# A change to a kernel

A Trainium2 kernel in Tile. Each change is traced through the code before it is run; then its result is given, and at the end why.

## The inputs

From the reference program:

~~~python
kernel_name = 'mk_seq_postln_d1_jaxref_r8_3449e5'
~~~

The reference program's inputs, by name, type and shape:

~~~text
L0_attn_x: float32 [2, 1024, 256]
L0_attn_Wq: float32 [256, 256]
L0_attn_Wk: float32 [256, 64]
L0_attn_Wv: float32 [256, 64]
L0_attn_Wo: float32 [256, 256]
L0_ffn_router_w: float32 [8, 256]
L0_ffn_gate_up_proj: float32 [8, 256, 1024]
L0_ffn_down_proj: float32 [8, 512, 256]
L0_ffn_shared_gate_w: float32 [256, 512]
L0_ffn_shared_up_w: float32 [256, 512]
L0_ffn_shared_down_w: float32 [512, 256]
~~~

## The kernel

This version passes the check below. Parts that the changes do not touch are left out, as marked.

~~~python
from contextlib import ExitStack
import concourse.bass as bass
import concourse.tile as tile
from concourse import mybir
from concourse.bass import ts
from concourse.masks import make_identity
from concourse._compat import with_exitstack
F32 = mybir.dt.float32
I32 = mybir.dt.int32
AF = mybir.ActivationFunctionType
ALU = mybir.AluOpType
AX = mybir.AxisListType
PSUM = bass.MemoryType.PSUM
P = 128
N_HEAD = 16
N_KV = 4
REP = N_HEAD // N_KV
HD = 16
PAD = 32
ROW_POS = 0
ROW_MAX = 1
ROW_HEAD = 16
EPS = 1e-5
MASKED = -3.0e38
def alibi_slopes():
    start = 2.0 ** (-(2.0 ** (-(4 - 3))))
    return [start * start**i for i in range(N_KV)]
@with_exitstack
def attn_moe_postln_kernel(
# ... lines 30 to 43 left out
):
    nc = tc.nc
    B, T, C = x.shape
    E, _, F2 = gate_up.shape
    FF = F2 // 2
    KC = C // P
    FC = FF // P
    QT = T // P
    NTT = B * QT
    TB = 512
    TPB = TB // P
    HALF = N_KV // 2
    NS = NTT + E - 1
    ROW = C + 4
# ... lines 58 to 60 left out
    const = ctx.enter_context(tc.tile_pool(name="const", bufs=1))
    stat = ctx.enter_context(tc.tile_pool(name="stat", bufs=4))
    attn_scope = ExitStack()
    acon = attn_scope.enter_context(tc.tile_pool(name="acon", bufs=1))
    xs = const.tile([P, NTT, C], F32, tag="xs", name="xs")
    wq_raw = acon.tile([P, KC, C], F32, tag="wq_raw", name="wq_raw")
    wk_raw = acon.tile([P, KC, N_KV * HD], F32, tag="wk_raw", name="wk_raw")
    wv_sb = acon.tile([P, KC, N_KV * HD], F32, tag="wv", name="wv_sb")
    wo_sb = acon.tile([P, KC, C], F32, tag="wo", name="wo_sb")
    rw_raw = acon.tile([E, C], F32, tag="rw_raw", name="rw_raw")
# ... lines 71 to 78 left out
    sh_gu = const.tile([P, KC, F2], F32, tag="sh_gu", name="sh_gu")
    sh_d = const.tile([P, FC, C], F32, tag="sh_d", name="sh_d")
# ... lines 81 to 83 left out
    ident = const.tile([P, P], F32, tag="ident", name="ident")
    make_identity(nc, ident)
    neg_half = const.tile([P, 1], F32, tag="neg_half", name="neg_half")
    nc.gpsimd.memset(neg_half, -0.5)
    wq_pad = acon.tile([P, KC, REP, N_KV, PAD], F32, tag="wq_pad", name="wq_pad")
    wk_pad = acon.tile([P, KC, N_KV, PAD], F32, tag="wk_pad", name="wk_pad")
# ... lines 90 to 104 left out
    rowsel = acon.tile([P, 2], F32, tag="rowsel", name="rowsel")
    qbias = acon.tile([P, 1], F32, tag="qbias", name="qbias")
    slopes = acon.tile([P, N_KV], F32, tag="slopes", name="slopes")
# ... lines 108 to 114 left out
    kaug = acon.tile([P, T], F32, tag="kaug", name="kaug")
    nc.gpsimd.iota(
        kaug, [[1, T]], base=0, channel_multiplier=0, allow_small_or_imprecise_dtypes=True
    )
    nc.vector.tensor_scalar(kaug, kaug, rowsel[:, 0:1], rowsel[:, 1:2], ALU.mult, ALU.add)
    mnegs = []
    for i in range(2):
        m = acon.tile([P, REP, N_KV, PAD], F32, tag=f"mneg{i}", name=f"mneg{i}")
        nc.gpsimd.memset(m, 0.0)
        mnegs.append(m)
    vs = []
    for b in range(B):
        v = acon.tile([P, QT, N_KV, PAD], F32, tag=f"v{b}", name=f"v_{b}")
# ... lines 128 to 130 left out
    iota_e = const.tile([P, E], F32, tag="iota_e", name="iota_e")
# ... lines 132 to 134 left out
    x1T = const.tile([P, KC, NTT * P], F32, tag="x1T", name="x1T")
    rwT = acon.tile([P, KC, E], F32, tag="rwT", name="rwT")
    logits = const.tile([P, NTT, E], F32, tag="logits", name="logits")
    slot_x = tc.dram_tile([NS * P, ROW], F32, name="slot_x")
    slot_z = tc.dram_tile([NS * P, C], F32, name="slot_z")
    empty = acon.tile([P, ROW], F32, tag="empty", name="empty")
# ... lines 141 to 150 left out
    def layernorm(t):
        st = stat.tile([P, nc.vector.BN_STATS_DIM], F32, tag="bn", name="bn")
        mv = stat.tile([P, nc.vector.BN_AGGR_DIM], F32, tag="mv", name="mv")
        rstd = stat.tile([P, 1], F32, tag="rstd", name="rstd")
        nc.vector.bn_stats(st, t)
        nc.vector.bn_aggr(mv, st)
        nc.vector.tensor_scalar_add(rstd, mv[:, 1:2], EPS)
        nc.gpsimd.tensor_tensor(rstd, rstd, neg_half, ALU.pow)
        nc.vector.tensor_scalar(t, t, mv[:, 0:1], rstd, ALU.subtract, ALU.mult)
    with (
        tc.tile_pool(name="xT", bufs=1) as xTp,
        tc.tile_pool(name="qk", bufs=2) as qkp,
        tc.tile_pool(name="probT", bufs=4) as ptp,
        tc.tile_pool(name="rowmax", bufs=2) as mp,
        tc.tile_pool(name="y", bufs=2) as yp,
        tc.tile_pool(name="ps_st", bufs=3, space=PSUM) as ps_st,
        tc.tile_pool(name="ps_y", bufs=1, space=PSUM) as ps_y,
        tc.tile_pool(name="ps_m", bufs=1, space=PSUM) as ps_m,
        tc.manual_schedule(engines={mybir.EngineType.PE}),
    ):
        rps = ps_m.tile([P, KC, E], F32, tag="m", name="rps")
        for c in range(KC):
            nc.tensor.transpose(rps[:, c, :], rw_raw[:, ts(c, P)], ident[:E, :E])
        nc.vector.tensor_copy(rwT, rps)
        qT, kT, xT = {}, {}, {}
        def do_xT(b, i):
            if i == 0:
                xT[b] = xTp.tile([P, KC, T], F32, tag="xT", name=f"xT_{b}")
            for c in range(KC):
                tp = ps_m.tile([P, 4, P], F32, tag="m", name="xtp")
                for j in range(4):
                    nc.tensor.transpose(tp[:, j, :], xs[:, b * QT + i + j, ts(c, P)], ident)
                nc.scalar.copy(xT[b][:, c, i * P : (i + 4) * P], tp.rearrange("p a b -> p (a b)"))
                yield
        def project(dst, b, w, i):
            for c in range(KC):
                nc.tensor.matmul(
                    dst,
                    lhsT=w(c),
                    rhs=xT[b][:, c, i : i + 512],
                    start=(c == 0),
                    stop=(c == KC - 1),
                )
        def do_k(b, i):
            if i == 0:
                kT[b] = qkp.tile([P, T], F32, tag="kT", name=f"kT_{b}")
                qT[b] = qkp.tile([P, REP, T], F32, tag="qT", name=f"qT_{b}")
            pj = ps_m.tile([P, 512], F32, tag="m", name="kpj")
            project(pj, b, lambda c: wk_pad[:, c].rearrange("p g d -> p (g d)"), i)
            nc.vector.tensor_add(kT[b][:, i : i + 512], pj, kaug[:, i : i + 512])
            yield
        def do_q(b, i, wide):
            if wide:
                for r in range(0, REP, 2):
                    pj = ps_st.tile([P, 2, 512], F32, tag="st", name="qpj")
                    for j in range(2):
                        project(
                            pj[:, j],
                            b,
                            lambda c, r=r + j: wq_pad[:, c, r].rearrange("p g d -> p (g d)"),
                            i,
                        )
                    nc.scalar.activation(
                        qT[b][:, r : r + 2, i : i + 512], pj, AF.Identity, bias=qbias
                    )
                    yield
            else:
                for r in range(REP):
                    pj = ps_m.tile([P, 512], F32, tag="m", name="qpj")
                    project(
                        pj, b, lambda c, r=r: wq_pad[:, c, r].rearrange("p g d -> p (g d)"), i
                    )
                    nc.scalar.activation(
                        qT[b][:, r, i : i + 512], pj, AF.Identity, bias=qbias
                    )
                    yield
        def do_v(b, i):
            pv = ps_m.tile([P, 4, N_KV, HD], F32, tag="m", name="pv")
            for j in range(4):
                for c in range(KC):
                    nc.tensor.matmul(
                        pv[:, j].rearrange("p g d -> p (g d)"),
                        lhsT=xT[b][:, c, ts(i + j, P)],
                        rhs=wv_sb[:, c, :],
                        start=(c == 0),
                        stop=(c == KC - 1),
                    )
            nc.vector.tensor_copy(vs[b][:, i : i + 4, :, 0:HD], pv)
            yield
        def projections(b, i, wide=False):
            yield from do_xT(b, i)
            yield from do_k(b, i * P)
            yield from do_q(b, i * P, wide)
            yield from do_v(b, i)
        def s_units(b, qt):
            units = [(0, REP, qt, 1)]
            done = 0
            while done < qt:
                n = 4 if qt - done >= 4 else 2 if qt - done >= 2 else 1
                units += [(r, 4 // n, done, n) for r in range(0, REP, 4 // n)]
                done += n
            return [(b, qt, k, *u) for k, u in enumerate(units)]
        rowmax, parts = {}, {}
        def start_s(unit, h):
            b, qt, k, r0, nr, key, n = unit
            if k == 0 and (b, qt) not in rowmax:
                rowmax[b, qt] = (
                    mp.tile([P, N_KV, REP, P], F32, tag="diag", name="diag"),
                    mp.tile([P, N_KV, REP, 4], F32, tag="past", name="past"),
                )
                parts[b, qt] = {qt: 0}
            parts[b, qt].setdefault(key, len(parts[b, qt]))
            sp = ps_st.tile([P, HALF, 512], F32, tag="st", name="s_ps")
            mms = []
            for r in range(nr):
                for j in range(HALF):
                    rows = slice((h * HALF + j) * PAD, (h * HALF + j + 1) * PAD)
                    mms.append(
                        lambda r=r, j=j, rows=rows: nc.tensor.matmul(
                            sp[:, j, r * n * P : (r + 1) * n * P],
                            lhsT=qT[b][rows, r0 + r, ts(qt, P)],
                            rhs=kT[b][rows, key * P : (key + n) * P],
                            start=True,
                            stop=True,
                        )
                    )
            return sp, mms
        def end_s(unit, h, sp, last):
            b, qt, k, r0, nr, key, n = unit
            diag, past = rowmax[b, qt]
            gs = slice(h * HALF, (h + 1) * HALF)
            if k:
                nc.vector.tensor_reduce(
                    past[:, gs, r0 : r0 + nr, parts[b, qt][key]],
                    sp.rearrange("p j (r k) -> p j r k", r=nr),
                    AX.X,
                    ALU.max,
                    negate=True,
                )
            else:
                nc.scalar.copy(diag[:, gs].rearrange("p g r k -> p g (r k)"), sp)
                if last:
                    nc.gpsimd.affine_select(
                        out=diag,
                        in_=diag,
                        pattern=[[0, REP * N_KV], [-1, P]],
                        compare_op=ALU.is_ge,
                        fill=MASKED,
                        base=0,
                        channel_multiplier=1,
                    )
                    nc.vector.tensor_reduce(
                        past[:, :, :, 0], diag, AX.X, ALU.max, negate=True
                    )
        qS = {}
        def spread_maxima(b, qt):
            past = rowmax.pop((b, qt))[1]
            mneg = mnegs[qt % 2]
            nc.vector.tensor_reduce(
                mneg[:, :, :, ROW_MAX].rearrange("p r g -> p g r"),
                past[:, :, :, : len(parts[b, qt])],
                AX.X,
                ALU.min,
            )
            mT = ps_m.tile([P, REP, P], F32, tag="m", name="mT")
            for r in range(REP):
                nc.tensor.transpose(mT[:, r, :], mneg[:, r].rearrange("p g d -> p (g d)"), ident)
            q = mp.tile([P, REP, P], F32, tag="qS", name="qS")
            nc.vector.tensor_add(q, qT[b][:, :, ts(qt, P)], mT)
            qS[b, qt] = q
        probs, yTs = {}, {}
        def start_t(b, qt, kt, h):
            tp = ps_st.tile([P, HALF, 512], F32, tag="st", name="t_ps")
            mms = []
            for j in range(HALF):
                rows = slice((h * HALF + j) * PAD, (h * HALF + j + 1) * PAD)
                mms.append(
                    lambda j=j, rows=rows: nc.tensor.matmul(
                        tp[:, j, :],
                        lhsT=kT[b][rows, ts(kt, P)],
                        rhs=qS[b, qt][rows].rearrange("p r q -> p (r q)"),
                        start=True,
                        stop=True,
                    )
                )
            return tp, mms
        def end_t(b, qt, kt, h, tp):
            if (b, qt, kt) not in probs:
                if kt == qt:
                    p = ptp.tile([P, N_KV, 512], F32, tag="pD", name="pD", bufs=2)
                else:
                    p = ptp.tile([P, N_KV, 512], F32, tag="pT", name="pT")
                probs[b, qt, kt] = p
            p = probs[b, qt, kt][:, h * HALF : (h + 1) * HALF, :]
            if kt == qt:
                nc.scalar.copy(p, tp)
                nc.gpsimd.affine_select(
                    out=p,
                    in_=p,
                    pattern=[[0, HALF * REP], [1, P]],
                    compare_op=ALU.is_ge,
                    fill=MASKED,
                    base=0,
                    channel_multiplier=-1,
                )
                nc.scalar.activation(p, p, AF.Exp)
            else:
                nc.scalar.activation(p, tp, AF.Exp)
        def product(b, qt, kt, start, stop):
            p = probs.pop((b, qt, kt))
            if start:
                yTs[b, qt] = ps_y.tile([P, 512], F32, tag="y", name="yT")
            for g in range(N_KV):
                nc.tensor.matmul(
                    yTs[b, qt][g * PAD : (g + 1) * PAD],
                    lhsT=vs[b][:, kt, g, :],
                    rhs=p[:, g, :],
                    start=start,
                    stop=stop,
                )
        def finish(b, qt):
            tt = b * QT + qt
            y_raw = yp.tile([P, REP, P], F32, tag="y_raw", name="y_raw")
            y_n = yp.tile([P, N_KV, REP, HD], F32, tag="y_n", name="y_n")
            y_nT = yp.tile([P, KC, P], F32, tag="y_nT", name="y_nT")
            nc.scalar.copy(y_raw.rearrange("p r q -> p (r q)"), yTs.pop((b, qt)))
            yield
            yq = ps_m.tile([P, REP, N_KV, PAD], F32, tag="m", name="yq")
            for r in range(REP):
                nc.tensor.transpose(yq[:, r].rearrange("p g d -> p (g d)"), y_raw[:, r, :], ident)
            rs = stat.tile([P, REP, N_KV], F32, tag="rs", name="rs")
            nc.vector.reciprocal(rs, yq[:, :, :, HD])
            nc.vector.tensor_mul(
                y_n.rearrange("p g r d -> p r g d"),
                yq[:, :, :, 0:HD],
                rs.unsqueeze(3).broadcast_to([P, REP, N_KV, HD]),
            )
            yield
            tp = ps_m.tile([P, KC, P], F32, tag="m", name="ytp")
            for c in range(KC):
                nc.tensor.transpose(
                    tp[:, c, :], y_n.rearrange("p g r d -> p (g r d)")[:, ts(c, P)], ident
                )
            nc.scalar.copy(y_nT, tp)
            yield
            o_ps = ps_m.tile([P, C], F32, tag="m", name="o_ps")
            for c in range(KC):
                nc.tensor.matmul(
                    o_ps, lhsT=y_nT[:, c, :], rhs=wo_sb[:, c, :], start=(c == 0), stop=(c == KC - 1)
                )
            nc.vector.tensor_add(xs[:, tt, :], xs[:, tt, :], o_ps)
            layernorm(xs[:, tt, :])
            yield
            yield
            tp = ps_m.tile([P, KC, P], F32, tag="m", name="x1tp")
            for c in range(KC):
                nc.tensor.transpose(tp[:, c, :], xs[:, tt, ts(c, P)], ident)
            nc.scalar.copy(x1T[:, :, ts(tt, P)], tp)
            yield
            lg = ps_m.tile([P, E], F32, tag="m", name="lg")
            for c in range(KC):
                nc.tensor.matmul(
                    lg,
                    lhsT=x1T[:, c, ts(tt, P)],
                    rhs=rwT[:, c, :],
                    start=(c == 0),
                    stop=(c == KC - 1),
                )
            nc.vector.tensor_copy(logits[:, tt, :], lg)
            yield
        order = [(0, qt) for qt in range(QT)] + [(1, qt) for qt in reversed(range(QT))]
        steps, first = [], {}
        for b, qt in order:
            first[b, qt] = len(steps)
            steps += [(b, qt, kt) for kt in [qt, *range(qt)]]
        queue = [(u, first[b, qt] - 2) for b, qt in order for u in s_units(b, qt)]
        def run(*bursts):
            bursts = [list(m) for m in bursts]
            while any(bursts):
                for m in bursts:
                    for mm in m[:HALF]:
                        mm()
                    del m[:HALF]
        def s_alone():
            unit, _ = queue.pop(0)
            sps = [start_s(unit, h) for h in range(2)]
            run(*[m for _, m in sps])
            for h in range(2):
                end_s(unit, h, sps[h][0], h == 1)
        def drain(pieces, n):
            for _ in range(n):
                next(pieces, None)
        for _ in projections(0, 0, wide=True):
            pass
        later_half = projections(0, 4)
        s_alone()
        while queue[0][1] < 0:
            drain(later_half, 2)
            s_alone()
        spread_maxima(*order[0])
        fill = (p for i in (0, 4) for p in projections(1, i))
        products, posts = [], []
        def next_product():
            args, _ = products.pop(0)
            product(*args)
            if args[4]:
                posts.append(finish(*args[:2]))
        def next_posts():
            for p in list(posts):
                if next(p, posts) is posts:
                    posts.remove(p)
        def between(n, nxt):
            for _ in range(2):
                if products and products[0][1] <= n:
                    next_product()
            if nxt and n + 1 == first[nxt]:
                spread_maxima(*nxt)
            elif n >= 2:
                next(fill, None)
        for n, (b, qt, kt) in enumerate(steps):
            k = order.index((b, qt))
            nxt = order[k + 1] if k + 1 < len(order) else None
            want = 0
            for i, (_, due) in enumerate(queue):
                want = max(want, -(-(i + 1) // max(1, due - n + 1)))
            unit = queue.pop(0)[0] if queue else None
            want -= 1
            if unit:
                for h in range(2):
                    s = start_s(unit, 1 - h)
                    t = start_t(b, qt, kt, h)
                    run(s[1], t[1])
                    end_s(unit, 1 - h, s[0], h == 1)
                    end_t(b, qt, kt, h, t[0])
                    if h == 0:
                        between(n, nxt)
            else:
                ts_ = [start_t(b, qt, kt, h) for h in range(2)]
                run(*[m for _, m in ts_])
                for h in range(2):
                    end_t(b, qt, kt, h, ts_[h][0])
                between(n, nxt)
            while want > 0:
                s_alone()
                want -= 1
            next_posts()
            if n < 2:
                drain(later_half, 2)
            if kt != qt:
                products.append(((b, qt, kt, kt == 0, False), n + 1))
            if n + 1 == first.get(nxt, len(steps)):
                products.append(((b, qt, qt, qt == 0, True), n + 2 if qt == 0 else n + 1))
        while products or posts:
            if products:
                next_product()
            next_posts()
    attn_scope.close()
    with (
        tc.tile_pool(name="wgu", bufs=1) as wgup,
        tc.tile_pool(name="route", bufs=1) as rp,
        tc.tile_pool(name="h", bufs=2) as hp,
        tc.tile_pool(name="act", bufs=2) as actp,
        tc.tile_pool(name="slot", bufs=4) as slp,
        tc.tile_pool(name="ps_gu", bufs=2, space=PSUM) as ps_gu,
        tc.tile_pool(name="ps_d", bufs=2, space=PSUM) as ps_d,
        tc.tile_pool(name="ps_t", bufs=1, space=PSUM) as ps_t,
        tc.manual_schedule(engines={mybir.EngineType.PE}),
    ):
        wgu = wgup.tile([P, E, KC, F2], F32, tag="wgu", name="wgu")
        wd = wgup.tile([P, E, FC, C], F32, tag="wd", name="wd")
# ... lines 521 to 524 left out
        ones = rp.tile([P, P], F32, tag="ones", name="ones")
        nc.gpsimd.memset(ones, 1.0)
        before = rp.tile([P, P], F32, tag="before", name="before")
# ... lines 528 to 536 left out
        same_e = rp.tile([P, E], F32, tag="same_e", name="same_e")
# ... lines 538 to 540 left out
        earlier = rp.tile([P, NTT, E], F32, tag="earlier", name="earlier")
# ... lines 542 to 550 left out
        upto = rp.tile([P, E, E], F32, tag="upto", name="upto")
# ... lines 552 to 561 left out
        starts = rp.tile([P, NTT], F32, tag="starts", name="starts")
# ... lines 563 to 565 left out
        number = rp.tile([P, NS], F32, tag="number", name="number")
# ... lines 567 to 570 left out
        top = rp.tile([P, NTT], F32, tag="top", name="top")
        nc.vector.tensor_reduce(top, logits, AX.X, ALU.max)
        hot = rp.tile(full, F32, tag="hot", name="hot")
# ... lines 574 to 576 left out
        first_e = rp.tile([P, NTT], F32, tag="first_e", name="first_e")
        nc.vector.tensor_reduce(first_e, hot, AX.X, ALU.min)
        nc.vector.tensor_tensor(hot, hot, first_e.unsqueeze(2).broadcast_to(full), ALU.is_equal)
        sig = rp.tile([P, NTT], F32, tag="sig", name="sig")
        nc.scalar.activation(sig, top, AF.Sigmoid)
        xe = rp.tile([P, NTT, ROW], F32, tag="xe", name="xe")
# ... lines 583 to 589 left out
        slots = rp.tile([P, NTT], I32, tag="slots", name="slots")
        tile_e = rp.tile([P, NS], I32, tag="tile_e", name="tile_e")
        total = rp.tile([P, P], F32, tag="total", name="total")
        hot2 = hot.rearrange("p t e -> p (t e)")
        def count():
            tot = ps_t.tile([P, FC, P], F32, tag="t", name="tot")
            nc.tensor.matmul(tot[:, 0, 0:1], lhsT=hot2, rhs=ones[:, 0:1], start=True, stop=True)
            nc.vector.tensor_scalar_mul(total, ones, tot[:, 0, 0:1])
        def place():
            rank = ps_t.tile([P, FC, P], F32, tag="t", name="rank")
# ... lines 600 to 608 left out
            many = rp.tile([P, E, NTT], F32, tag="many", name="many")
            tiles = rp.tile([P, E], F32, tag="tiles", name="tiles")
            ends = rp.tile([P, E], F32, tag="ends", name="ends")
            base = rp.tile([P, E], F32, tag="base", name="base")
            pairs = rp.tile([P, E, E], F32, tag="pairs", name="pairs")
            n_e = rp.tile([P, E], F32, tag="n_e", name="n_e")
# ... lines 615 to 627 left out
            place_f = rp.tile(full, F32, tag="place_f", name="place_f")
            slot_f = rp.tile([P, NTT], F32, tag="slot_f", name="slot_f")
# ... lines 630 to 637 left out
            past_e = rp.tile([P, NS, E], F32, tag="past_e", name="past_e")
            tile_f = rp.tile([P, NS], F32, tag="tile_f", name="tile_f")
# ... lines 640 to 648 left out
            nc.vector.tensor_copy(tile_e, tile_f)
        def scatter(to, rows, index, last, group):
            inst = nc.gpsimd.indirect_dma_start(
                out=to,
                out_offset=bass.IndirectOffsetOnAxis(ap=index, axis=0),
                in_=rows,
                in_offset=None,
                bounds_check=last,
                oob_is_err=False,
            )
            tc.declare_no_dep(inst.ins, group=group, reason="rows differ")
            tc.add_to_no_dep_group(group, inst.ins)
        def shared(tb):
            xin = x1T[:, :, ts(tb, TB)]
            h = hp.tile([P, FC, TB], F32, tag="h", name="h")
            for f in range(FC):
                gp = ps_gu.tile([P, TB], F32, tag="g", name="gp")
                up = ps_gu.tile([P, TB], F32, tag="u", name="up")
# ... lines 667 to 675 left out
                sg = actp.tile([P, TB], F32, tag="sg", name="sg")
# ... lines 677 to 679 left out
        def shared_down(tb, h):
            for i in range(TPB):
                dp = ps_d.tile([P, C], F32, tag="d", name="dp")
# ... lines 683 to 693 left out
        def fetch(i):
            row = slp.tile([P, ROW], F32, tag="row", name="row")
            nc.sync.dma_start(out=row, in_=slot_x[ts(i, P), :])
            return row
        def fetch_z(i):
            z = slp.tile([P, C], F32, tag="z", name="z")
            nc.sync.dma_start(out=z, in_=slot_z[ts(i, P), :])
            return z
        def turn(row):
            tp = ps_t.tile([P, FC, P], F32, tag="t", name="xtp")
            for c in range(KC):
                nc.tensor.transpose(tp[:, c, :], row[:, ts(c, P)], ident)
            xT = slp.tile([P, KC, P], F32, tag="xT", name="slot_xT")
            nc.scalar.copy(xT, tp[:, :KC, :])
            return xT
        def gate_and_up(xT, e):
            gp = ps_gu.tile([P, FF], F32, tag="g", name="gp")
            up = ps_gu.tile([P, FF], F32, tag="u", name="up")
# ... lines 712 to 720 left out
            sg = actp.tile([P, FF], F32, tag="sg", name="sg")
            nc.scalar.activation(sg, gp, AF.Silu)
            h = slp.tile([P, FF], F32, tag="slot_h", name="slot_h", bufs=2)
            nc.vector.tensor_mul(h, sg, up)
            return h
        def turn_h(h):
            tp = ps_t.tile([P, FC, P], F32, tag="t", name="htp")
            for f in range(FC):
                nc.tensor.transpose(tp[:, f, :], h[:, ts(f, P)], ident)
            hT = slp.tile([P, FC, P], F32, tag="hT", name="slot_hT", bufs=2)
            nc.scalar.copy(hT, tp)
            return hT
        def down_and_norm(row, z, hT, e):
            dp = ps_d.tile([P, C], F32, tag="d", name="dp")
# ... lines 735 to 743 left out
            layernorm(z)
# ... lines 745 to 751 left out
        def expert_of(i):
            return nc.values_load(
                tile_e[0:1, i : i + 1],
                engines=(mybir.EngineType.PE,),
                min_val=0,
                max_val=E - 1,
                skip_runtime_bounds_check_because="a count of at most E, bounded by E - 1",
            )
# ... lines 760 to 789 left out
_INS = [
# ... lines 791 to 802 left out
_OUTS = [((2, 1024, 256), "float32")]
def kernel(**inputs):
# ... lines 805 to 810 left out
    arrays, args = {}, []
    for name in _INS:
        a = _np.ascontiguousarray(inputs[name])
        arrays[f"in_{name}_dram"] = a
        args.append(
            nc.dram_tensor(
# ... lines 817 to 819 left out
    for i, (shape, dtype) in enumerate(_OUTS):
        dt = _mybir.dt.from_np(_np.dtype(dtype))
        args.append(nc.dram_tensor(f"out_{i}_dram", shape, dt, kind="ExternalOutput").ap())
# ... lines 823 to 828 left out
~~~

## The check

Each version is built for the chip and then run in the instruction-level simulator with its race detector on. The run must end, and the outputs must be finite and agree with the reference within bounds. A version can fail by a data race, a semaphore race, a deadlock, NaN or inf, wrong values, a read of memory that it has not written, or a refusal by the build. The simulator fills memory that was never written with NaN and refuses most reads of bytes that still belong to an earlier tile. Tile gives a tile its slot at its first write; tiles of one tag take their slots in the order in which the code first writes them, while other ready work may be reordered; a deadlock over slots is found when the kernel is built. The race detector takes semaphore waits and drains, with what follows from them, as order. Queue order serves between TensorE's matmuls and transposes, except in the row-tile case below; on another engine it does not order a compute instruction's write after an earlier compute instruction's read, whatever the distance. It also counts as data races, when nothing orders them, two engines on one PSUM bank and 32-partition quadrant, reads included; two matmuls from different row tiles of one tiling mode into one bank and quadrant; and two Pool instructions in which different Q7 cores both read or both write the same 16 partitions, the cores being counted from each operand's start partition. A wait on an engine's compute instruction covers its earlier compute instructions. Most reads of SBUF or PSUM bytes last written under another tensor's name are refused, padding included.

## Change 1, to the kernel above

~~~diff
--- before.py
+++ after.py
@@ -22,6 +22,13 @@
 ROW_HEAD = 16
 EPS = 1e-5
 MASKED = -3.0e38
+LEAD = 10
+MANUAL = {
+    mybir.EngineType.PE,
+    mybir.EngineType.DVE,
+    mybir.EngineType.Activation,
+    mybir.EngineType.Pool,
+}
 def alibi_slopes():
     start = 2.0 ** (-(2.0 ** (-(4 - 3))))
     return [start * start**i for i in range(N_KV)]
@@ -156,7 +163,9 @@
         nc.vector.bn_aggr(mv, st)
         nc.vector.tensor_scalar_add(rstd, mv[:, 1:2], EPS)
         nc.gpsimd.tensor_tensor(rstd, rstd, neg_half, ALU.pow)
-        nc.vector.tensor_scalar(t, t, mv[:, 0:1], rstd, ALU.subtract, ALU.mult)
+        return lambda: nc.vector.tensor_scalar(
+            t, t, mv[:, 0:1], rstd, ALU.subtract, ALU.mult
+        )
     with (
         tc.tile_pool(name="xT", bufs=1) as xTp,
         tc.tile_pool(name="qk", bufs=2) as qkp,
@@ -166,67 +175,42 @@
         tc.tile_pool(name="ps_st", bufs=3, space=PSUM) as ps_st,
         tc.tile_pool(name="ps_y", bufs=1, space=PSUM) as ps_y,
         tc.tile_pool(name="ps_m", bufs=1, space=PSUM) as ps_m,
-        tc.manual_schedule(engines={mybir.EngineType.PE}),
+        tc.manual_schedule(engines=MANUAL),
     ):
-        rps = ps_m.tile([P, KC, E], F32, tag="m", name="rps")
-        for c in range(KC):
-            nc.tensor.transpose(rps[:, c, :], rw_raw[:, ts(c, P)], ident[:E, :E])
-        nc.vector.tensor_copy(rwT, rps)
         qT, kT, xT = {}, {}, {}
-        def do_xT(b, i):
-            if i == 0:
+        def pj_tile(name):
+            return ps_m.tile([P, 512], F32, tag="m", name=name)
+        def turn_x(b, c, i):
+            if b not in xT:
                 xT[b] = xTp.tile([P, KC, T], F32, tag="xT", name=f"xT_{b}")
-            for c in range(KC):
-                tp = ps_m.tile([P, 4, P], F32, tag="m", name="xtp")
-                for j in range(4):
-                    nc.tensor.transpose(tp[:, j, :], xs[:, b * QT + i + j, ts(c, P)], ident)
-                nc.scalar.copy(xT[b][:, c, i * P : (i + 4) * P], tp.rearrange("p a b -> p (a b)"))
-                yield
-        def project(dst, b, w, i):
+                kT[b] = qkp.tile([P, T], F32, tag="kT", name=f"kT_{b}")
+                qT[b] = qkp.tile([P, REP, T], F32, tag="qT", name=f"qT_{b}")
+            tp = pj_tile("xtp")
+            for j in range(4):
+                nc.tensor.transpose(tp[:, ts(j, P)], xs[:, b * QT + i + j, ts(c, P)], ident)
+            nc.scalar.copy(xT[b][:, c, i * P : (i + 4) * P], tp)
+        def project(dst, b, w, cols):
             for c in range(KC):
                 nc.tensor.matmul(
-                    dst,
-                    lhsT=w(c),
-                    rhs=xT[b][:, c, i : i + 512],
-                    start=(c == 0),
-                    stop=(c == KC - 1),
-                )
-        def do_k(b, i):
-            if i == 0:
-                kT[b] = qkp.tile([P, T], F32, tag="kT", name=f"kT_{b}")
-                qT[b] = qkp.tile([P, REP, T], F32, tag="qT", name=f"qT_{b}")
-            pj = ps_m.tile([P, 512], F32, tag="m", name="kpj")
-            project(pj, b, lambda c: wk_pad[:, c].rearrange("p g d -> p (g d)"), i)
-            nc.vector.tensor_add(kT[b][:, i : i + 512], pj, kaug[:, i : i + 512])
-            yield
-        def do_q(b, i, wide):
-            if wide:
-                for r in range(0, REP, 2):
-                    pj = ps_st.tile([P, 2, 512], F32, tag="st", name="qpj")
-                    for j in range(2):
-                        project(
-                            pj[:, j],
-                            b,
-                            lambda c, r=r + j: wq_pad[:, c, r].rearrange("p g d -> p (g d)"),
-                            i,
-                        )
-                    nc.scalar.activation(
-                        qT[b][:, r : r + 2, i : i + 512], pj, AF.Identity, bias=qbias
-                    )
-                    yield
-            else:
-                for r in range(REP):
-                    pj = ps_m.tile([P, 512], F32, tag="m", name="qpj")
-                    project(
-                        pj, b, lambda c, r=r: wq_pad[:, c, r].rearrange("p g d -> p (g d)"), i
-                    )
-                    nc.scalar.activation(
-                        qT[b][:, r, i : i + 512], pj, AF.Identity, bias=qbias
-                    )
-                    yield
-        def do_v(b, i):
-            pv = ps_m.tile([P, 4, N_KV, HD], F32, tag="m", name="pv")
-            for j in range(4):
+                    dst, lhsT=w(c), rhs=xT[b][:, c, cols], start=(c == 0), stop=(c == KC - 1)
+                )
+        def wq_of(r):
+            return lambda c: wq_pad[:, c, r].rearrange("p g d -> p (g d)")
+        def wk_of(c):
+            return wk_pad[:, c].rearrange("p g d -> p (g d)")
+        def do_k(b, i, n):
+            cols = slice(i * P, (i + n) * P)
+            pj = pj_tile("kpj")[:, : n * P]
+            project(pj, b, wk_of, cols)
+            nc.vector.tensor_add(kT[b][:, cols], pj, kaug[:, cols])
+        def do_q(b, r, i, n):
+            cols = slice(i * P, (i + n) * P)
+            pj = pj_tile("qpj")[:, : n * P]
+            project(pj, b, wq_of(r), cols)
+            nc.scalar.activation(qT[b][:, r, cols], pj, AF.Identity, bias=qbias)
+        def do_v(b, i, n):
+            pv = pj_tile("pv")[:, : n * N_KV * HD].rearrange("p (j g d) -> p j g d", j=n, d=HD)
+            for j in range(n):
                 for c in range(KC):
                     nc.tensor.matmul(
                         pv[:, j].rearrange("p g d -> p (g d)"),
@@ -235,13 +219,35 @@
                         start=(c == 0),
                         stop=(c == KC - 1),
                     )
-            nc.vector.tensor_copy(vs[b][:, i : i + 4, :, 0:HD], pv)
-            yield
-        def projections(b, i, wide=False):
-            yield from do_xT(b, i)
-            yield from do_k(b, i * P)
-            yield from do_q(b, i * P, wide)
-            yield from do_v(b, i)
+            nc.vector.tensor_copy(vs[b][:, i : i + n, :, 0:HD], pv)
+        def projections(b, i):
+            for c in range(KC):
+                yield 2, lambda c=c: turn_x(b, c, i)
+            for j in (0, 2):
+                yield 4, lambda j=j: do_k(b, i + j, 2)
+            for j in (0, 2):
+                for r in range(REP):
+                    yield 4, lambda r=r, j=j: do_q(b, r, i + j, 2)
+            for j in (0, 2):
+                yield 4, lambda j=j: do_v(b, i + j, 2)
+        def first_projections():
+            b, cols = 0, slice(0, 512)
+            xT[b] = xTp.tile([P, KC, T], F32, tag="xT", name=f"xT_{b}")
+            kT[b] = qkp.tile([P, T], F32, tag="kT", name=f"kT_{b}")
+            qT[b] = qkp.tile([P, REP, T], F32, tag="qT", name=f"qT_{b}")
+            tp = ps_st.tile([P, KC, 512], F32, tag="st", name="xtp0")
+            for c in range(KC):
+                for j in range(4):
+                    nc.tensor.transpose(tp[:, c, ts(j, P)], xs[:, j, ts(c, P)], ident)
+            nc.scalar.copy(xT[b][:, 0, cols], tp[:, 0])
+            nc.vector.tensor_copy(xT[b][:, 1, cols], tp[:, 1])
+            do_k(b, 0, 4)
+            for r in range(0, REP, 2):
+                pj = ps_st.tile([P, 2, 512], F32, tag="st", name="qpj0")
+                for j in range(2):
+                    project(pj[:, j], b, wq_of(r + j), cols)
+                    nc.scalar.activation(qT[b][:, r + j, cols], pj[:, j], AF.Identity, bias=qbias)
+            do_v(b, 0, 4)
         def s_units(b, qt):
             units = [(0, REP, qt, 1)]
             done = 0
@@ -249,14 +255,14 @@
                 n = 4 if qt - done >= 4 else 2 if qt - done >= 2 else 1
                 units += [(r, 4 // n, done, n) for r in range(0, REP, 4 // n)]
                 done += n
-            return [(b, qt, k, *u) for k, u in enumerate(units)]
+            return [(b, qt, *u) for u in units]
         rowmax, parts = {}, {}
         def start_s(unit, h):
-            b, qt, k, r0, nr, key, n = unit
-            if k == 0 and (b, qt) not in rowmax:
+            b, qt, r0, nr, key, n = unit
+            if (b, qt) not in rowmax:
                 rowmax[b, qt] = (
                     mp.tile([P, N_KV, REP, P], F32, tag="diag", name="diag"),
-                    mp.tile([P, N_KV, REP, 4], F32, tag="past", name="past"),
+                    mp.tile([P, N_KV, REP, 4], F32, tag="past", name="past", bufs=6),
                 )
                 parts[b, qt] = {qt: 0}
             parts[b, qt].setdefault(key, len(parts[b, qt]))
@@ -276,10 +282,10 @@
                     )
             return sp, mms
         def end_s(unit, h, sp, last):
-            b, qt, k, r0, nr, key, n = unit
+            b, qt, r0, nr, key, n = unit
             diag, past = rowmax[b, qt]
             gs = slice(h * HALF, (h + 1) * HALF)
-            if k:
+            if key != qt:
                 nc.vector.tensor_reduce(
                     past[:, gs, r0 : r0 + nr, parts[b, qt][key]],
                     sp.rearrange("p j (r k) -> p j r k", r=nr),
@@ -287,34 +293,41 @@
                     ALU.max,
                     negate=True,
                 )
-            else:
-                nc.scalar.copy(diag[:, gs].rearrange("p g r k -> p g (r k)"), sp)
-                if last:
-                    nc.gpsimd.affine_select(
-                        out=diag,
-                        in_=diag,
-                        pattern=[[0, REP * N_KV], [-1, P]],
-                        compare_op=ALU.is_ge,
-                        fill=MASKED,
-                        base=0,
-                        channel_multiplier=1,
-                    )
-                    nc.vector.tensor_reduce(
-                        past[:, :, :, 0], diag, AX.X, ALU.max, negate=True
+                return
+            nc.scalar.copy(diag[:, gs].rearrange("p g r k -> p g (r k)"), sp)
+            if last:
+                nc.gpsimd.affine_select(
+                    out=diag,
+                    in_=diag,
+                    pattern=[[0, REP * N_KV], [-1, P]],
+                    compare_op=ALU.is_ge,
+                    fill=MASKED,
+                    base=0,
+                    channel_multiplier=1,
+                )
+                for k in range(2):
+                    ks = slice(k * HALF, (k + 1) * HALF)
+                    at(
+                        slot + 2 + k,
+                        lambda ks=ks: nc.vector.tensor_reduce(
+                            past[:, ks, :, 0], diag[:, ks], AX.X, ALU.max, negate=True
+                        ),
                     )
         qS = {}
-        def spread_maxima(b, qt):
+        def join_maxima(b, qt):
             past = rowmax.pop((b, qt))[1]
-            mneg = mnegs[qt % 2]
             nc.vector.tensor_reduce(
-                mneg[:, :, :, ROW_MAX].rearrange("p r g -> p g r"),
+                mnegs[qt % 2][:, :, :, ROW_MAX].rearrange("p r g -> p g r"),
                 past[:, :, :, : len(parts[b, qt])],
                 AX.X,
                 ALU.min,
             )
+        def spread_maxima(b, qt):
             mT = ps_m.tile([P, REP, P], F32, tag="m", name="mT")
             for r in range(REP):
-                nc.tensor.transpose(mT[:, r, :], mneg[:, r].rearrange("p g d -> p (g d)"), ident)
+                nc.tensor.transpose(
+                    mT[:, r, :], mnegs[qt % 2][:, r].rearrange("p g d -> p (g d)"), ident
+                )
             q = mp.tile([P, REP, P], F32, tag="qS", name="qS")
             nc.vector.tensor_add(q, qT[b][:, :, ts(qt, P)], mT)
             qS[b, qt] = q
@@ -342,20 +355,20 @@
                     p = ptp.tile([P, N_KV, 512], F32, tag="pT", name="pT")
                 probs[b, qt, kt] = p
             p = probs[b, qt, kt][:, h * HALF : (h + 1) * HALF, :]
-            if kt == qt:
-                nc.scalar.copy(p, tp)
-                nc.gpsimd.affine_select(
-                    out=p,
-                    in_=p,
-                    pattern=[[0, HALF * REP], [1, P]],
-                    compare_op=ALU.is_ge,
-                    fill=MASKED,
-                    base=0,
-                    channel_multiplier=-1,
-                )
-                nc.scalar.activation(p, p, AF.Exp)
-            else:
+            if kt != qt:
                 nc.scalar.activation(p, tp, AF.Exp)
+                return
+            nc.scalar.copy(p, tp)
+            nc.gpsimd.affine_select(
+                out=p,
+                in_=p,
+                pattern=[[0, HALF * REP], [1, P]],
+                compare_op=ALU.is_ge,
+                fill=MASKED,
+                base=0,
+                channel_multiplier=-1,
+            )
+            at(slot + 1, lambda: nc.scalar.activation(p, p, AF.Exp))
         def product(b, qt, kt, start, stop):
             p = probs.pop((b, qt, kt))
             if start:
@@ -368,13 +381,16 @@
                     start=start,
                     stop=stop,
                 )
+            if stop:
+                posts.append([slot + 1, finish(b, qt)])
+                posts[-1].append(next(posts[-1][1]))
         def finish(b, qt):
             tt = b * QT + qt
             y_raw = yp.tile([P, REP, P], F32, tag="y_raw", name="y_raw")
             y_n = yp.tile([P, N_KV, REP, HD], F32, tag="y_n", name="y_n")
             y_nT = yp.tile([P, KC, P], F32, tag="y_nT", name="y_nT")
             nc.scalar.copy(y_raw.rearrange("p r q -> p (r q)"), yTs.pop((b, qt)))
-            yield
+            yield 2, 1
             yq = ps_m.tile([P, REP, N_KV, PAD], F32, tag="m", name="yq")
             for r in range(REP):
                 nc.tensor.transpose(yq[:, r].rearrange("p g d -> p (g d)"), y_raw[:, r, :], ident)
@@ -385,28 +401,27 @@
                 yq[:, :, :, 0:HD],
                 rs.unsqueeze(3).broadcast_to([P, REP, N_KV, HD]),
             )
-            yield
+            yield 1, 1
             tp = ps_m.tile([P, KC, P], F32, tag="m", name="ytp")
             for c in range(KC):
                 nc.tensor.transpose(
                     tp[:, c, :], y_n.rearrange("p g r d -> p (g r d)")[:, ts(c, P)], ident
                 )
             nc.scalar.copy(y_nT, tp)
-            yield
+            yield 4, 1
             o_ps = ps_m.tile([P, C], F32, tag="m", name="o_ps")
             for c in range(KC):
                 nc.tensor.matmul(
                     o_ps, lhsT=y_nT[:, c, :], rhs=wo_sb[:, c, :], start=(c == 0), stop=(c == KC - 1)
                 )
             nc.vector.tensor_add(xs[:, tt, :], xs[:, tt, :], o_ps)
-            layernorm(xs[:, tt, :])
-            yield
-            yield
+            at(slot + 2, layernorm(xs[:, tt, :]))
+            yield 1, 4
             tp = ps_m.tile([P, KC, P], F32, tag="m", name="x1tp")
             for c in range(KC):
                 nc.tensor.transpose(tp[:, c, :], xs[:, tt, ts(c, P)], ident)
             nc.scalar.copy(x1T[:, :, ts(tt, P)], tp)
-            yield
+            yield 2, 1
             lg = ps_m.tile([P, E], F32, tag="m", name="lg")
             for c in range(KC):
                 nc.tensor.matmul(
@@ -417,13 +432,16 @@
                     stop=(c == KC - 1),
                 )
             nc.vector.tensor_copy(logits[:, tt, :], lg)
-            yield
         order = [(0, qt) for qt in range(QT)] + [(1, qt) for qt in reversed(range(QT))]
         steps, first = [], {}
         for b, qt in order:
             first[b, qt] = len(steps)
             steps += [(b, qt, kt) for kt in [qt, *range(qt)]]
-        queue = [(u, first[b, qt] - 2) for b, qt in order for u in s_units(b, qt)]
+        s_queue = [u for b, qt in order for u in s_units(b, qt)]
+        slot = 0
+        deferred, posts, products = [], [], []
+        def at(when, what):
+            deferred.append((when, what))
         def run(*bursts):
             bursts = [list(m) for m in bursts]
             while any(bursts):
@@ -431,79 +449,81 @@
                     for mm in m[:HALF]:
                         mm()
                     del m[:HALF]
-        def s_alone():
-            unit, _ = queue.pop(0)
+        def after_burst():
+            for d in [d for d in deferred if d[0] <= slot]:
+                deferred.remove(d)
+                d[1]()
+        def pieces(room):
+            if fill and len(fill) * due > total * (due - slot):
+                room -= fill[0][0] + 2
+                fill.pop(0)[1]()
+            while room > 0:
+                for p in posts:
+                    if p[0] <= slot and p[2][0] <= room:
+                        room -= p[2][0] + 2
+                        p[2] = next(p[1], None)
+                        if p[2] is None:
+                            posts.remove(p)
+                        else:
+                            p[0] = slot + p[2][1]
+                        break
+                else:
+                    if not fill or fill[0][0] > room:
+                        return
+                    room -= fill[0][0] + 2
+                    fill.pop(0)[1]()
+        def gap(room):
+            nonlocal slot
+            after_burst()
+            if products and products[0][0] <= slot:
+                product(*products.pop(0)[1])
+                room -= 4
+            for k in order:
+                if slot == 2 * first[k] - 3:
+                    join_maxima(*k)
+                if slot == 2 * first[k] - 2:
+                    spread_maxima(*k)
+                    room -= 4
+            pieces(room)
+            slot += 1
+        first_projections()
+        rps = ps_m.tile([P, KC, E], F32, tag="m", name="rps")
+        for c in range(KC):
+            nc.tensor.transpose(rps[:, c, :], rw_raw[:, ts(c, P)], ident[:E, :E])
+        nc.vector.tensor_copy(rwT, rps)
+        fill = list(projections(0, 4))
+        total, due = len(fill), 0
+        slot = -LEAD
+        for _ in range(LEAD):
+            unit = s_queue.pop(0)
             sps = [start_s(unit, h) for h in range(2)]
             run(*[m for _, m in sps])
             for h in range(2):
                 end_s(unit, h, sps[h][0], h == 1)
-        def drain(pieces, n):
-            for _ in range(n):
-                next(pieces, None)
-        for _ in projections(0, 0, wide=True):
-            pass
-        later_half = projections(0, 4)
-        s_alone()
-        while queue[0][1] < 0:
-            drain(later_half, 2)
-            s_alone()
-        spread_maxima(*order[0])
-        fill = (p for i in (0, 4) for p in projections(1, i))
-        products, posts = [], []
-        def next_product():
-            args, _ = products.pop(0)
-            product(*args)
-            if args[4]:
-                posts.append(finish(*args[:2]))
-        def next_posts():
-            for p in list(posts):
-                if next(p, posts) is posts:
-                    posts.remove(p)
-        def between(n, nxt):
-            for _ in range(2):
-                if products and products[0][1] <= n:
-                    next_product()
-            if nxt and n + 1 == first[nxt]:
-                spread_maxima(*nxt)
-            elif n >= 2:
-                next(fill, None)
+            gap(7)
+        for _, piece in fill:
+            piece()
+        fill = [p for i in (0, 4) for p in projections(1, i)]
+        total, due = len(fill), 2 * (first[order[QT]] - LEAD) - 2
         for n, (b, qt, kt) in enumerate(steps):
-            k = order.index((b, qt))
-            nxt = order[k + 1] if k + 1 < len(order) else None
-            want = 0
-            for i, (_, due) in enumerate(queue):
-                want = max(want, -(-(i + 1) // max(1, due - n + 1)))
-            unit = queue.pop(0)[0] if queue else None
-            want -= 1
-            if unit:
-                for h in range(2):
-                    s = start_s(unit, 1 - h)
-                    t = start_t(b, qt, kt, h)
-                    run(s[1], t[1])
+            unit = s_queue.pop(0) if s_queue else None
+            for h in range(2):
+                t = start_t(b, qt, kt, h)
+                s = start_s(unit, 1 - h) if unit else (None, [])
+                run(t[1], s[1])
+                end_t(b, qt, kt, h, t[0])
+                if unit:
                     end_s(unit, 1 - h, s[0], h == 1)
-                    end_t(b, qt, kt, h, t[0])
-                    if h == 0:
-                        between(n, nxt)
-            else:
-                ts_ = [start_t(b, qt, kt, h) for h in range(2)]
-                run(*[m for _, m in ts_])
-                for h in range(2):
-                    end_t(b, qt, kt, h, ts_[h][0])
-                between(n, nxt)
-            while want > 0:
-                s_alone()
-                want -= 1
-            next_posts()
-            if n < 2:
-                drain(later_half, 2)
-            if kt != qt:
-                products.append(((b, qt, kt, kt == 0, False), n + 1))
-            if n + 1 == first.get(nxt, len(steps)):
-                products.append(((b, qt, qt, qt == 0, True), n + 2 if qt == 0 else n + 1))
+                if h == 1:
+                    if kt != qt:
+                        products.append((2 * n + 2, (b, qt, kt, kt == 0, False)))
+                    if n + 1 == len(steps) or steps[n + 1][:2] != (b, qt):
+                        ready = max(2 * n + 2, 2 * first[b, qt] + 4)
+                        products.append((ready, (b, qt, qt, qt == 0, True)))
+                gap(6)
         while products or posts:
-            if products:
-                next_product()
-            next_posts()
+            gap(6)
+        after_burst()
     attn_scope.close()
     with (
         tc.tile_pool(name="wgu", bufs=1) as wgup,
@@ -741,7 +761,7 @@
                     stop=(f == FC - 1),
                 )
             nc.vector.tensor_add(z, z, dp)
-            layernorm(z)
+            layernorm(z)()
             scatter(
                 out.flatten_outer_dims(),
                 z,
~~~

### Trace

1. Hunks in order.
- `LEAD = 10`; `MANUAL` puts DVE, Activation and Pool under `manual_schedule` with PE.
- `layernorm` returns its last op as a lambda; `mv` and `rstd` (`stat`, 4 slots) live longer.
- `rps` moves behind `first_projections`; `pj_tile` (tag "m", 1 slot); `turn_x` becomes a piece, and `do_k`, `do_q`, `do_v` become pieces two tiles wide.
- `projections` yields (cost, piece); `first_projections` uses "st" tiles `[P,2,512]`.
- Units lose `k`; "past" gets 6 slots, "diag" keeps 2.
- `end_s` defers the diagonal reduces to `slot+2` and `slot+3`; `join_maxima` is split off.
- `end_t` defers the diagonal Exp to `slot+1`.
- `product` starts `finish`; yields carry (cost, delay).
- New driver: `gap`, `pieces`, `due`.
- `layernorm(z)()` in the second phase.

2. Sizes. T=1024, C=256, B=2, so QT=8, KC=2, 72 steps. For batch 0, `first` is 0, 1, 3, 6, 10, 15, 21, 28; `first[1,7]` = 36, then 44, 51, 57, 62, 66, 69, 71. Units per qt: 1, 2, 3, 4, 5, 6, 7, 8 (qt7: diagonal, 4, 2, 1), which equals the steps per qt. Unit u runs at slot u−10 for u<10, otherwise in step u−10, at slots 2(u−10) and 2(u−10)+1. PSUM: "st" 3×2 banks, "y" 1, "m" 1, total 8, as before. "past" grows by 4×256 B per partition, which is small.

3. `first_projections`. `tp[:, 0]` is bank 0, read by ACT; `tp[:, 1]` is bank 1, read by DVE, so no bank is shared. `do_k(b, 0, 4)` writes 512 columns, one bank. `pv` takes 256 columns for n=4. Its groups share a bank, but each closes with `stop` before the next `start`; the Trainium skill, page "PSUM — Partial Sum Buffer", states that a group's first matmul clears bits and leaves data, so earlier columns survive.

4. Lead-in, `due = 0`, 14 pieces with costs 2,2,4,…. The test `len(fill) * 0 > total * (0 - slot)` is false for negative slots. Room 7 takes a cost 2 piece (7→3) and a second one (3→−1), or one cost 4 piece (7→1).
- −10: both `turn_x`; −9, −8: `do_k`; −7 to −3: `do_q` r0–r3 for j=0, then r0 for j=2.
- −2: `spread_maxima(0,0)` leaves room 3, no piece; −1: r1 for j=2.
- `for _, piece in fill` flushes the rest before slot 0.
The lead units 0–9 cover qt 0–3 only and read columns below 512, written by `first_projections`. Unit 10 (qt4) starts at slot 0, after the flush. The diagonal of (0,0) runs at −10, reduces at −8 and −7, joins at −3, spreads at −2.

5. Does "diag" with 2 slots block? Lead diagonals are written at −10, −9, −7, −4. The third needs the first freed: its last reduce is emitted in the gap of −7, after the ACT copy in code but on DVE, and nothing on DVE ahead of it waits on that copy. No cycle forms. Later diagonals are released within four slots.

6. Does "past" with 6 slots block? It is released at slot 2f−3 and first written near 2(f−10)+2. At slot 0 (0,2) and (0,3) are live, (0,1) having joined at −1. At the tail, (1,3) f=62, (1,2) 66, (1,1) 69, (1,0) 71 have first writes near 106, 114, 120 and 125, with joins at 121, 129, 135, 139; at most four are live. Every unit of a tile ends before its join: the last of (1,7), u=43, ends at slot 67 and the join is at 69.

7. Batch 1 fill. `total` = 28, `due` = 2(36−10)−2 = 50. The first batch 1 unit is u=36, step 26, slot 52: the diagonal of (1,7), which reads `qT[1]` and `kT[1]` at columns 896–1023. A forced pop happens when 50·len > 28·(50−slot), one per gap. The bound falls by 0.56 per slot, so one pop per gap keeps pace. At slot 47 the bound is 84, so len falls to at most 1; at 49, 50 > 28 pops the last. All pieces are emitted before slot 52. `xT` has 1 slot: `xT[1]` is first written by `turn_x(1,0,0)` in gap 0 or 1, and every reader of `xT[0]` was emitted by the flush. "kT" and "qT" have 2 slots for 2 batches. `turn_x(1, …)` reads `xs` tiles 8–15 before `finish` of batch 1 overwrites them.

8. Diagonal probabilities against their product. For step n=f the Exps are deferred to 2f+1 (h=0) and 2f+2 (h=1). The product has `ready = max(2n+2, 2f+4)`, and `after_burst` runs first in `gap`, so both Exps precede it.

9. Product order, one per gap, FIFO.
- (0,0): appended at slot 1, ready 4.
- Step 1 appends nothing. Step 2 (0,1,0) appends ready 6 and the diagonal with max(6,6)=6.
- Slot 4 pops (0,0,0), slot 6 pops (0,1,0), slot 7 the diagonal.
- Step 4 gives ready 10; step 5 gives 12, then the diagonal at 13.
The `y_raw` copy is emitted inside `product` at `stop`, before the next `start` on the single "y" slot. "pD" has 2 slots: (0,0) is written at 0 and freed at 4, (0,1) at 2 and freed at 7, and (0,2) is written at 6 into the slot of (0,0). In general the diagonal product of tile k−1 comes at 2f_k+1, while pD of k+1 is written at 2f_{k+1}, which is later. At the tail, (1,0) is written at 142 and needs (1,2), freed at 139. "pT" lives about three slots in 4 slots.

10. "qS", 2 slots. qS of k+1 is written at 2f_{k+1}−2, and the readers of k−1 ended at 2f_k−1. For (0,1), f=1 gives join at −1 and spread at 0, the second slot. (0,2) spreads at 4, with (0,0) finished at 1. `mnegs[qt % 2]`: (0,7) and (1,7) share index 1; the spread at 54 precedes the join at 69, and Tile orders that write after the read.

11. `finish` pacing. `at(slot + 2, layernorm(...))` fires before the `x1tp` piece, delayed by 4. `mv` and `rstd` are held for two slots, and one cost 4 piece fits a gap, so at most three are live in 4 slots. "y_raw" has 2 slots: the copies come at 4, 7, 13. Piece `yq` of (0,0) needs room 2: gap 4 has room −2 and the piece is not due; gap 5 has 28 or fewer fill items and room is at worst 6−4−2=0. With two pieces popped at slot 1 (forced, then room 2) and one each at 2 and 3, len is 24 or less, so 1200 > 1260 is false at slot 5 and `yq` runs. Posts come before fill, so both early `yq` pieces are out well before 13. The tail stops are at 139, 143, 146; fill is empty and free gaps at 141, 145 and 147 take `yq` in list order. "y_n" and "y_nT" of (1,1) and (1,0) wait only on older posts, which the list serves first.

12. Tag "m". Every piece writes and evacuates its tile within itself, so the single slot always frees with earlier instructions. The loop `while products or posts: gap(6)` ends, since cost 4 fits room 6. The last layernorm lambda fires before its `x1tp`.

13. Fixed order on four engines. Emission follows data order, so every wait points backward, apart from the DVE release in step 5. `manual_schedule` for DVE, ACT and Pool is builder behaviour. The lines of `down_and_norm` are partly left out; the printed call applies the lambda at once.

14. Forecast. No certain fault was found. The riskiest new access is the read of batch 1 `qT` and `kT` at slot 52, closed by `total, due = len(fill), 2 * (first[order[QT]] - LEAD) - 2` with the forced pop. A slot deadlock under the fixed order is the remaining risk. The version should pass.

Verdict before the run: it passes the check (chance of passing: 72 in 100).

### Result

The version passed the check. It also gave the right result on a Trainium2 chip.

## Why change 1 passed

A near version read memory that it had not written, or went out of bounds:

~~~text
RuntimeError: Attempt to read data for sbuf tensor qT_1_512 (id: 49) accessed memory that's uninitialized
~~~

From that version to this one:

~~~diff
--- before.py
+++ after.py
@@ -455,4 +455,7 @@
                 d[1]()
         def pieces(room):
+            if fill and len(fill) * due > total * (due - slot):
+                room -= fill[0][0] + 2
+                fill.pop(0)[1]()
             while room > 0:
                 for p in posts:
@@ -490,5 +493,5 @@
         nc.vector.tensor_copy(rwT, rps)
         fill = list(projections(0, 4))
-        early = len(fill)
+        total, due = len(fill), 0
         slot = -LEAD
         for _ in range(LEAD):
@@ -502,4 +505,5 @@
             piece()
         fill = [p for i in (0, 4) for p in projections(1, i)]
+        total, due = len(fill), 2 * (first[order[QT]] - LEAD) - 2
         for n, (b, qt, kt) in enumerate(steps):
             unit = s_queue.pop(0) if s_queue else None
@@ -514,5 +518,5 @@
                     if kt != qt:
                         products.append((2 * n + 2, (b, qt, kt, kt == 0, False)))
-                    if n + 1 == len(steps) or steps[n + 1][1] != qt:
+                    if n + 1 == len(steps) or steps[n + 1][:2] != (b, qt):
                         ready = max(2 * n + 2, 2 * first[b, qt] + 4)
                         products.append((ready, (b, qt, qt, qt == 0, True)))
~~~

The tight place is the read of batch 1 `qT`. The rule comes from the code and the check: the piece that writes a range must be emitted before the unit that reads it, and most reads of unwritten bytes, these matmuls' among them, are refused.

`s_queue` runs `LEAD` = 10 units ahead, so the diagonal of (1,7), unit 36, starts at slot 52. It reads `qT[1]` columns 896–1023 for all four `r`, written by pieces 23–26 of the 28 in `fill`.

The protection is `if fill and len(fill) * due > total * (due - slot)` with `due = 2 * (first[order[QT]] - LEAD) - 2` = 50. After gap s, `len(fill)` is at most 0.56·(50−s), so `fill` is empty after gap 49.

Without the forced pop, a cost 4 piece needs a gap with no product and no spread. Gaps 0–51 hold 24 products and one lone spread, leaving 27. Six `o_ps` pieces take six, leaving at most 21 for the 22 cost 4 pieces up to piece 26. That bound is loose: cheaper posts are served first and spoil most of those gaps, so only pieces 1–7 are out before slot 52, and columns 896–1023 of `kT[1]` (piece 18) are unwritten as well. The message names `qT_1_512`, the `lhsT` of the `start_s` matmuls. The message does not name the reader, but the `start_s` matmuls of that unit are the first reads of `qT[1]` in the code. The other changed line, `steps[n + 1][:2] != (b, qt)`, first matters at step 35, after slot 52.

The trace in hindsight. The forecast was right. Step 7 decided it: `due` = 50 and the forced pop empty `fill` before slot 52.

Step 11 has three false statements, none fatal.
- "two pieces popped at slot 1 (forced, then room 2)": one `turn_x` pops at slot 0 (room 2) and one at slot 1, unforced, as 1350 > 1372 is false. The length 24 at slot 5 stands.
- "141, 145 and 147 take `yq`": the slots are 140, 145 and 148.
- "Posts come before fill, so both early `yq` pieces are out well before 13": the forced pop comes before the posts and takes gaps 8, 9 and 11, so `yq` of (0,1) runs only at slot 12. The copy at 13 needs only the slot of (0,0), freed at 5.

Step 13 rested on `manual_schedule` behaviour and on the partly left-out `down_and_norm`. The build and the chip run settle the slot deadlock doubt, including the forward "diag" wait of step 5.

To carry over. When a hand-written driver emits producers as fill work into leftover room while consumers run a fixed distance ahead, compute the slot of the first consumer and check that some line forces the producer list out before it.
